# A change to a kernel

A Trainium2 kernel in raw Bass. Each change is traced through the code before it is run; then its result is given, and at the end why.

## The inputs

From the reference program:

~~~python
kernel_name = 'mk_decoder_postln_d2_seqx_r4_6eb10c'
~~~

The reference program's inputs, by name, type and shape:

~~~text
x: float32 [8, 256, 256]
ctx_1024: float32 [8, 256, 256]
fside_BxSxS2_0: float32 [8, 256, 256]
mask_BxS2_bf1: bool [8, 256]
mask_BxSxS2_ik1: int32 [8, 256, 256]
L0_attn_W: float32 [768, 256]
L0_attn_b: float32 [768]
L0_xattn_Wq: float32 [256, 256]
L0_xattn_Wk: float32 [256, 256]
L0_xattn_Wv: float32 [256, 256]
L0_xattn_Wo: float32 [256, 256]
L0_xattn_bo: float32 [256]
L0_xattn_g1: float32 [256]
L0_xattn_b1: float32 [256]
L0_xattn_g2: float32 [256]
L0_xattn_b2: float32 [256]
L0_ffn_n1_w: float32 [256]
L0_ffn_n2_w: float32 [256]
L0_ffn_wq: float32 [256, 256]
L0_ffn_wk: float32 [256, 256]
L0_ffn_wv: float32 [256, 256]
L0_ffn_wo: float32 [256, 256]
L0_ffn_qn_w: float32 [16]
L0_ffn_kn_w: float32 [16]
L0_ffn_gate_w: float32 [4, 256]
L0_ffn_e0_up: float32 [512, 256]
L0_ffn_e0_down: float32 [256, 512]
L0_ffn_e1_w1: float32 [512, 256]
L0_ffn_e1_w2: float32 [512, 256]
L0_ffn_e1_down: float32 [256, 512]
L0_ffn_e2_l1: float32 [512, 256]
L0_ffn_e2_l2: float32 [512, 512]
L0_ffn_e2_l3: float32 [512, 512]
L0_ffn_e2_l4: float32 [256, 512]
L0_ffn_e3_down: float32 [256, 256]
L0_ffn_e3_up: float32 [512, 256]
L0_ffn_e3_out: float32 [256, 512]
L1_attn_ln_w: float32 [256]
L1_attn_ln_b: float32 [256]
L1_attn_Wq: float32 [256, 256]
L1_attn_bq: float32 [256]
L1_attn_Wk: float32 [256, 256]
L1_attn_bk: float32 [256]
L1_attn_Wv: float32 [256, 256]
L1_attn_bv: float32 [256]
L1_attn_Wo: float32 [256, 256]
L1_attn_bo: float32 [256]
L1_xattn_wq_k: float32 [256, 256]
L1_xattn_wq_b: float32 [256]
L1_xattn_wk_k: float32 [256, 256]
L1_xattn_wk_b: float32 [256]
L1_xattn_wv_k: float32 [256, 256]
L1_xattn_wv_b: float32 [256]
L1_xattn_wo_k: float32 [256, 256]
L1_xattn_wo_b: float32 [256]
L1_ffn_wg: float32 [256, 8]
L1_ffn_w1: float32 [8, 256, 1024]
L1_ffn_b1: float32 [8, 1024]
L1_ffn_w2: float32 [8, 1024, 256]
L1_ffn_b2: float32 [8, 256]
~~~

## The kernel

This version passes the check below. Parts that the changes do not touch are left out, as marked.

~~~python
from contextlib import ExitStack
import numpy as np
import concourse.bass as bass
from concourse import mybir
F32 = mybir.dt.float32
F32R = mybir.dt.float32r
BF16 = mybir.dt.bfloat16
I32 = mybir.dt.int32
U32 = mybir.dt.uint32
U8 = mybir.dt.uint8
ALU = mybir.AluOpType
ACT = mybir.ActivationFunctionType
AX = mybir.AxisListType
P = 128
B, S, C = 8, 256, 256
H, D = 16, 16
CC = C // P
TT = S // P
PAIRS = H // 2
LAYERS = 5
UNITS = LAYERS * B
RING = 3
MSLOTS, ESLOTS, BANKS = 1, 1, 4
EXPERT_TILES = 8
VSTEP = 17
VROWS = 16 * VSTEP + 16
FFN, CTX = 2, 3
HID = 512
E1, DFF, CAP = 8, 1024, int(1.25 * B * S / 8)
KEEP = 192
SKIP = C - KEEP
Q_PARTS = (0, 0, 1)
K_PARTS = (0, 1, 0)
ROWS = D * len(Q_PARTS)
SHIFT = 2
# ... lines 36 to 41 stand in the diff
    def __call__(self, *label):
        key = self.name, self.known["part"], label
        self.count += self.step
        assert self.known["pass"] or not label or key not in self.known, key
        self.known[key] = self.count
        return self.sem, self.step
    def at(self, *label):
        key = self.name, self.known["part"], label
        assert not self.known["pass"] or key in self.known, key
        return self.sem, self.known.get(key, self.step)
def build(nc, t, known):
    known["part"] = "first"
    outer = ExitStack()
    with outer:
        x5_dram = nc.dram_tensor("x5_rows", [B * S, C], F32, kind="Internal").ap()
        slots_dram = nc.dram_tensor("slot_rows", [E1 * CAP, C], F32, kind="Internal").ap()
        expert_dram = nc.dram_tensor("expert_rows", [E1 * CAP, C], F32, kind="Internal").ap()
        with ExitStack() as ctx:
            attention_layers(nc, outer, ctx, t, known, x5_dram)
# ... lines 61 to 74 stand in the diff
        3: {-20: ["H"], -19: ["T"], -16: ["q"], -14: ["k"], -12: ["swap"], -10: ["xb"], -9: ["split"],
            -6: ["stack"], -4: ["v"]},
        4: {-15: ["masks"], -14: ["keys"], -13: ["T"], -10: ["q"], -9: ["xb"], -8: ["k"],
            -6: ["stack"], -5: ["turn masks"], -3: ["v"], 5: ["group"]},
    }
    AFTER = {8: ["parts", "shift"], 21: ["y0", "y1"], 23: ["yT"], 26: ["w"], 27: ["norm"]}
# ... lines 81 to 85 left out
    for u in range(UNITS):
        l, b = divmod(u, B)
        at = lambda n: PAIRS * u + n
        for where in (BEFORE[l], AFTER):
            for n, steps in where.items():
                for step in steps:
                    if not (l == 2 and step == "norm"):
                        put(at(n), ENDS if step == "parts" else OTHER, step, u, 0)
        if l == 2:
            for n, steps in EXPERT.items():
                for step in steps:
                    put(at(n), OTHER, step, u, 0)
# ... lines 98 to 110 stand in the diff
                    put(at(n), OTHER, "reload", u, kind)
        if u < B - 1:
            put(at(-10), OTHER, "x", u + 1, 0)
        if 2 <= u < 2 + EXPERT_TILES:
            put(at(3), OTHER, "expert weights", u, u - 2)
    order = []
    for at in sorted(slots):
        order += [step for _, step in sorted(slots[at], key=lambda x: x[0])]
    return order
def attention_layers(nc, outer, ctx, t, known, x5_dram):
    def sb(name, shape, dt=F32):
        return ctx.enter_context(nc.sbuf_tensor(name, shape, dt))
    def semaphore(name):
        return outer.enter_context(nc.semaphore(name))
    def signal(name, step=1):
        return Signal(name, semaphore(name), known, step)
    ident = sb("ident", [P, P])
    ident_b = sb("ident_b", [P, P], BF16)
    causal_q = sb("causal_q", [P, P], BF16)
    causal_k = sb("causal_k", [P, P], BF16)
    rope_swap = sb("rope_swap", [P, P])
    head_sum = sb("head_sum", [P, 2 * CC, 2 * H])
    head_spread = sb("head_spread", [2 * H, 2 * CC, P])
    rope_cos = sb("rope_cos", [P, S])
    rope_sin = sb("rope_sin", [P, S])
    sum_cols = sb("sum_cols", [P, 32])
# ... lines 137 to 142 left out
    WEIGHT_OF = {kind: sb(f"weight_{kind}", [P, CC, C]) for kind in "qkvw"}
# ... lines 144 to 155 left out
    HTF = sb("hTf", [P, CC, S])
    KT = [up1b[:, k, :].rearrange("p (c s) -> p c s", c=CC) for k in range(2)]
    QK = sb("qk", [P, 2, CC, S])
    CB = QK[:, 0, :, :]
    MASKS = [QK[:, n, :, :].bitcast(I32) for n in range(2)]
    TMP = sb("tmp", [P, 2, CC, S])
    SP = sb("split", [P, 4, CC * S], F32R)
    QKS = [sb(f"stack{k}", [P, PAIRS, 2, S], F32R) for k in range(RING)]
    V = [sb(f"v{k}", [P, TT, VROWS]) for k in range(RING)]
    PR = sb("probs", [P, 5, 2, TT, S])
    HID_A, HID_B = [sb(f"hidden{k}", [P, 4, S]) for k in range(2)]
    HID_C = PR[:, 4, :, :, :].rearrange("p a b c -> p (a b) c")
    O = sb("o", [P, 4, S])
    Y = sb("y", [P, TT, C])
    YT = sb("yT", [P, CC, S])
    T = [sb(f"t{k}", [P, TT, C]) for k in range(2)]
    NQ = [l2[:, k, 0:S].bitcast(BF16).rearrange("p (a s) -> p a s", a=TT) for k in range(RING)]
    NK = [l2[:, k, S:2 * S].bitcast(BF16).rearrange("p (a s) -> p a s", a=TT) for k in range(RING)]
    GP = [l3[:, k, :].rearrange("p (a s) -> p a s", a=TT) for k in range(2)]
# ... lines 175 to 177 left out
    MV = [sb(f"amv{k}", [P, TT, 2]) for k in range(4)]
    VE = [sb(f"ave{k}", [P, 3, TT]) for k in range(4)]
    RSTD = [sb(f"arstd{k}", [P, 3, TT]) for k in range(4)]
    RATIO = sb("ratio", [P, B, 2, TT])
    MX = sb("mx", [P, TT, 2, PAIRS])
    MB = sb("max_parts", [P, TT, 2, SHIFT, PAIRS])
    MT = sb("mT", [SHIFT * H, S], F32R)
    RS = sb("rs", [P, TT, H])
    NT = TMP[0:2 * H, 0, 0, :]
    GT = sb("gt", [P, 10, TT, 4])
    GM = sb("gmx", [P, 6, TT])
    MSLOT = [ctx.enter_context(nc.psum_tensor(f"mslot{i}", [P, 2, TT, S], F32)) for i in range(MSLOTS)]
    ESLOT = [ctx.enter_context(nc.psum_tensor(f"eslot{i}", [P, 2, TT, S], F32)) for i in range(ESLOTS)]
    BANK = [ctx.enter_context(nc.psum_tensor(f"bank{i}", [P, 2, S], F32)) for i in range(BANKS)]
    bank_filled = signal("bank_filled")
# ... lines 193 to 198 stand in the diff
    maxed = signal("maxed")
    dve_step = signal("dve_step")
    act_step = signal("act_step")
    pool_step = signal("pool_step")
    dve_chain = signal("dve_chain")
    pool_chain = signal("pool_chain")
# ... lines 205 to 211 left out
    stack_in = [[signal(f"stack_in{k}{c}", 16) for c in range(CC)] for k in range(RING)]
    shift_in = [[signal(f"shift_in{k}{a}", 16) for a in range(2)] for k in range(RING)]
# ... lines 214 to 217 left out
    COL = {n: i for i, n in enumerate(
# ... lines 219 to 231 left out
    values = lambda u, kt, h: V[u % RING][:, kt, VSTEP * h:VSTEP * h + 32]
    heads_of = lambda u, tt: V[u % RING][:, tt, 0:VSTEP * H].rearrange("p (h d) -> p h d", d=VSTEP)
    eps_f, eps_n = 1.1920929e-07, 1e-5
    layer = lambda u: u // B
# ... lines 236 to 242 left out
    with nc.Block() as block:
        @block.sync
        def _(sp):
            sp.dma_start(Y[:, 0, 0:P], t["causal_q"]).then_inc(consts_in, 16)
            sp.dma_start(Y[:, 1, 0:P], t["causal_k"]).then_inc(consts_in, 16)
# ... lines 248 to 251 left out
        def _(pool):
# ... lines 253 to 255 left out
            pool.memset(sum_cols[:, 0:D], 0.0)
            pool.memset(sum_cols[:, D:32], 1.0)
            for k in range(RING):
                pool.memset(V[k][:, :, :], 1.0)
        @block.vector
        def _(dve):
            for k in range(RING):
# ... lines 263 to 266 left out
            dve.tensor_copy(ident_b[:, :], ident[:, :])
            dve.tensor_copy(causal_q[:, :], Y[:, 0, 0:P])
            dve.tensor_copy(causal_k[:, :], Y[:, 1, 0:P])
    block = ctx.enter_context(nc.Block())
    ORDER = schedule()
    def bank_of(*label):
        return BANK[known.get(("bank", label), 0)]
    def mixing(u, p):
        if layer(u) == 4 and p % 2 == 0:
            return mixed.at(u, p)
        return bank_filled.at("o", u, p // 2)
    def shift_transfer(u, a):
        first, end = shift_rows(layer(u))
# ... lines 280 to 288 stand in the diff
              "down": dve_read}
    def reader(label):
        kind, u = label[:2]
        if kind == "v":
            return dve_read if layer(u) in VROW else act_read
        if kind in ("q", "k"):
            return act_read if layer(u) in (2, 3) else dve_read
        return READER[kind]
    def last_stack(u):
        return [stack_in[u % RING][c].at(u) for c in range(CC)]
    @block.tensor
    def _(pe):
        last_in_bank = [None] * BANKS
        turn_of = {"bank": 0}
        def bank(*label):
            at = turn_of["bank"] % BANKS
            turn_of["bank"] += 1
            if last_in_bank[at] is not None:
                pe.wait_ge(*reader(last_in_bank[at]).at(*last_in_bank[at]))
            last_in_bank[at] = label
            known["bank", label] = at
            return BANK[at]
        def transposes(label, src):
            ps = bank(*label)
            for c in range(CC):
                for tt in range(TT):
                    mm = pe.transpose(ps[:, c, tt * P:(tt + 1) * P], src[:, tt, c * P:(c + 1) * P], ident[:, :])
            mm.then_inc(*bank_filled(*label))
        def turn(u):
            l, b = divmod(u, B)
            if l == 0:
                pe.wait_ge(*x_in[b].at())
                transposes(("T", u), X[b])
            elif l == 4:
                pe.wait_ge(*pool_step.at("x", u - B))
                transposes(("T", u), X[b])
            else:
                pe.wait_ge(*pool_step.at("h", u))
                transposes(("T", u), HN)
        def source(u):
            l = layer(u)
            if l == 1:
                pe.wait_ge(*act_read.at("TC", u))
# ... lines 332 to 336 left out
        def project(kind, u, src):
            pe.wait_ge(*weight_in[kind].at(layer(u)))
            ps = bank(kind, u)
            for co in range(CC):
                for ci in range(CC):
                    mm = pe.matmul(ps[:, co, :], WEIGHT_OF[kind][:, ci, co * P:(co + 1) * P], src[:, ci, :],
                                   start=ci == 0, stop=ci == CC - 1)
            mm.then_inc(*bank_filled(kind, u))
        def project_rows(kind, u, src):
            pe.wait_ge(*weight_in[kind].at(layer(u)))
            ps = bank(kind, u)
            for tt in range(TT):
                for ci in range(CC):
                    mm = pe.matmul(ps[:, tt, :], src[:, ci, tt * P:(tt + 1) * P], WEIGHT_OF[kind][:, ci, :],
                                   start=ci == 0, stop=ci == CC - 1)
            mm.then_inc(*bank_filled(kind, u))
        def rotary_partners(u):
            for n, kind in enumerate(("q", "k")):
                pe.wait_ge(*act_read.at(kind, u))
                ps = bank(kind + "2", u)
                pe.matmul(ps[:, :, :], rope_swap[:, :], QK[:, n, :, :], start=True, stop=True)\
                    .then_inc(*bank_filled(kind + "2", u))
        def head_sums(u):
            ps = bank("sums", u)
            pe.wait_ge(*act_step.at("sqk", u))
            for n in range(2):
                for c in range(CC):
                    mm = pe.matmul(ps[0:2 * H, 0, :], head_sum[:, n * CC + c, :], TMP[:, n, c, :],
                                   start=n + c == 0, stop=n * CC + c == 2 * CC - 1)
            mm.then_inc(*bank_filled("sums", u))
        def spread_inverses(u):
            pe.wait_ge(*dve_step.at("inverse", u))
            for n, kind in enumerate(("q", "k")):
                ps = bank(kind + "2", u)
# ... lines 371 to 400 stand in the diff
            mm.then_inc(*max_filled(u, p))
        def turn_maxima(u):
            ps = bank("neg", u)
            pe.wait_ge(*dve_step.at("parts", u))
            for qt in range(TT):
                mm = pe.transpose(ps[0:SHIFT * H, 0, qt * P:(qt + 1) * P],
                                  MB[:, qt, :, :, :].rearrange("p a b c -> p (a b c)"), ident[:, :])
            mm.then_inc(*bank_filled("neg", u))
        def scores_for_exp(u, p):
            l = layer(u)
# ... lines 411 to 433 stand in the diff
            mm.then_inc(*exp_filled(u, p))
        def mix_four(u, g):
            l = layer(u)
            if g == 0:
                pe.wait_ge(*reader(("v", u)).at("v", u))
            ps = bank("o", u, g)
            pe.wait_ge(*exped.at(u, 2 * g + 1))
            for kt in range(TT):
                q0 = kt * P if l in CAUSAL else 0
                for j in range(4):
                    mm = pe.matmul(ps[32 * j:32 * j + 32, 0, q0:S], values(u, kt, 4 * g + j),
                                   PR[:, (2 * g + j // 2) % 4, j % 2, kt, q0:S], start=kt == 0, stop=kt == TT - 1)
            mm.then_inc(*bank_filled("o", u, g))
# ... lines 447 to 470 stand in the diff
            ps = bank("y", u, qt)
            for g in range(4):
                mm = pe.transpose(ps[:, g // 2, (g % 2) * P:(g % 2 + 1) * P], O[:, g, qt * P:(qt + 1) * P],
                                  ident[:, :])
            mm.then_inc(*bank_filled("y", u, qt))
        def expert(kind, u, w, src, kc, halves=2):
            for part in range(halves):
                ps = bank(kind, u, part)
                for j in range(2):
                    o = (2 * part + j) * P
                    for k in range(kc):
                        mm = pe.matmul(ps[:, j, :], w[:, k, o:o + P], src[:, k, :], start=k == 0, stop=k == kc - 1)
                mm.then_inc(*bank_filled(kind, u, part))
        def expert_down(u, e, src):
            ps = bank("down", u, e)
            for tt in range(TT):
                for k in range(4):
                    mm = pe.matmul(ps[:, tt, 0:KEEP], src[:, k, tt * P:(tt + 1) * P], downs[:, e, k, :],
                                   start=k == 0, stop=k == 3)
            mm.then_inc(*bank_filled("down", u, e))
        for step, u, n in ORDER:
            l = layer(u)
# ... lines 493 to 499 stand in the diff
                project("q", u, HT[u % 2])
            elif step == "k":
                project("k", u, source(u))
            elif step == "v":
                project_rows("v", u, source(u))
            elif step == "sums":
                head_sums(u)
            elif step == "spread":
# ... lines 508 to 513 stand in the diff
                turn_maxima(u)
            elif step == "exp":
                scores_for_exp(u, n)
            elif step == "mix" and l == 4:
                mix_weighted(u, n)
            elif step == "mix":
# ... lines 520 to 530 left out
            elif step == "Tf":
                pe.wait_ge(*dve_step.at("hf", u))
                transposes(("Tf", u), Y)
            elif step == "gate":
# ... lines 535 to 537 left out
                for tt in range(TT):
                    for ci in range(CC):
                        mm = pe.matmul(ps[:, tt, 0:4], HTF[:, ci, tt * P:(tt + 1) * P], gate[:, ci, :],
                                       start=ci == 0, stop=ci == CC - 1)
                mm.then_inc(*bank_filled("gate", u))
# ... lines 543 to 574 left out
    def _(act):
# ... lines 576 to 586 left out
        def read_projected(kind, u):
            n, l = "qk".index(kind), layer(u)
            act.wait_ge(*bank_filled.at(kind, u))
            ps = bank_of(kind, u)
            bias = (QB, KB)[n].get(l)
            if l in (2, 3) and u > 2 * B:
                act.wait_ge(*dve_step.at("split", u - 1))
# ... lines 594 to 603 left out
            if u >= 1:
                for c in range(CC):
                    act.wait_ge(*stack_in[(u - 1) % RING][c].at(u - 1))
            high = SP[:, 2 * n, :].rearrange("p (c t) -> p c t", c=CC)
            if bias is None:
                a = act.activation(high, ps[:, :, :], ACT.Copy)
            else:
                for c in range(CC):
                    a = act.activation(high[:, c, :], ps[:, c, :], ACT.Identity, bias=col(bias, c))
# ... lines 613 to 622 stand in the diff
            if l in CAUSAL:
                for kt in range(TT):
                    e = act.activation(PR[:, k, :, kt, kt * P:S], ps[:, :, kt, kt * P:S], ACT.Exp, scale=0.25)
            else:
                e = act.activation(PR[:, k, :, :, :].rearrange("p a k q -> p (a k q)"),
                                   ps[:, :, :, :].rearrange("p a k q -> p (a k q)"), ACT.Exp, scale=0.25)
            e.then_inc(*exped(u, p))
        def hidden(kind, u, dst, func, through, halves=2):
            if through is not None:
                act.wait_ge(*through)
            for part in range(halves):
                act.wait_ge(*bank_filled.at(kind, u, part))
                act.activation(dst[:, 2 * part:2 * part + 2, :], bank_of(kind, u, part)[:, :, :], func)\
                   .then_inc(*act_read(kind, u, part))
        free = {k: None for k in range(4)}
        for step, u, n in ORDER:
            l = layer(u)
            if step == "T":
                read_turned("T", u, HT[u % 2], GAIN.get(l))
            elif step == "TC":
                read_turned("TC", u, KT[u % 2], ("g2", "b2"))
            elif step in ("q", "k"):
                read_projected(step, u)
            elif step == "v" and l not in VROW:
                act.wait_ge(*bank_filled.at("v", u))
                for tt in range(TT):
                    a = act.activation(heads_of(u, tt)[:, :, 0:D],
                                       bank_of("v", u)[:, tt, :].rearrange("p (h d) -> p h d", d=D), ACT.Copy)
                a.then_inc(*act_read("v", u))
            elif step == "sums":
                act.wait_ge(*bank_filled.at("sums", u))
                act.activation(NT, bank_of("sums", u)[0:2 * H, 0, :], ACT.Sqrt,
                               bias=eps_col[0:2 * H, :], scale=1.0 / D).then_inc(*act_read("sums", u))
            elif step == "shift":
                if u >= 1:
                    for a in range(2):
                        act.wait_ge(*shift_in[(u - 1) % RING][a].at(u - 1))
                act.wait_ge(*bank_filled.at("neg", u))
                act.activation(MT[:, :], bank_of("neg", u)[0:SHIFT * H, 0, :], ACT.Copy)\
                   .then_inc(*act_read("neg", u))
                act.wait_ge(*act_read.at("neg", u))
# ... lines 664 to 670 stand in the diff
            elif step == "yT" and l > 0:
                read_turned("yT", u, YT, None)
            elif step == "Tf":
                read_turned("Tf", u, HTF, GAIN["f"])
            elif step == "route":
                act.wait_ge(*dve_step.at("gate_sub", u))
# ... lines 677 to 692 left out
    def _(dve):
# ... lines 694 to 696 left out
        def statistics(k, src, label, mean_square):
# ... lines 698 to 706 left out
            a.then_inc(*dve_step("stat", *label))
# ... lines 708 to 721 left out
        def read_values(u):
# ... lines 723 to 726 left out
            if l == 4 and u < 4 * B + RING:
                dve.wait_ge(*pool_step.at("v_zeros", u))
# ... lines 729 to 744 left out
        def split(u):
            l = layer(u)
            full = [QK[:, n, :, :].rearrange("p a b -> p (a b)") for n in range(2)]
            for c in range(CC):
                dve.wait_ge(*stack_in[(u - 1) % RING][c].at(u - 1))
            for n, kind in enumerate("qk"):
                dve.wait_ge(*dve_read.at(kind + "2", u))
                if l == 3:
                    dve.wait_ge(*pool_step.at("cos" + kind, u))
                    then(dve.tensor_tensor(QK[:, n, :, :], QK[:, n, :, :], TMP[:, n, :, :], ALU.add))
                dve.tensor_copy(SP[:, 2 * n, :], full[n]).then_inc(*dve_step("high " + kind, u))
            for n, kind in enumerate("qk"):
                dve.wait_ge(*dve_step.at("high " + kind, u))
                a = dve.tensor_tensor(SP[:, 2 * n + 1, :], full[n], SP[:, 2 * n, :], ALU.subtract)
            a.then_inc(*dve_step("split", u))
        def maximum(u, p):
            l = layer(u)
            if p == 0 and u >= 1:
                dve.wait_ge(*dve_step.at("parts", u - 1))
# ... lines 764 to 770 left out
            a.then_inc(*maxed(u, p))
        def maxima_parts(u):
            m = MX[:, :, :, :].rearrange("p q a h -> p (q a) h")
            high, low = [MB[:, :, :, j, :].rearrange("p q a h -> p (q a) h") for j in range(2)]
            dve.wait_ge(*maxed.at(u, PAIRS - 1))
            then(dve.tensor_scalar(high.bitcast(F32R), m, -1.0, None, ALU.mult))
            dve.scalar_tensor_tensor(out=low.bitcast(F32R), in0=m, scalar=-1.0, in1=high, op0=ALU.mult, op1=ALU.subtract)\
               .then_inc(*dve_step("parts", u))
        def outputs(u, qt):
            dve.wait_ge(*bank_filled.at("y", u, qt))
# ... lines 781 to 783 left out
            dve.tensor_tensor(dst, ps[:, :, 0:D], RS[:, qt, :].unsqueeze(2).to_broadcast([P, H, D]), ALU.mult)\
               .then_inc(*dve_read("y", u, qt))
        def residual(u):
            l, b = divmod(u, B)
            t_, x_ = T[u % 2][:, :, :], X[b][:, :, :]
            if u >= 2:
                dve.wait_ge(*pool_step.at("x", u - 2))
# ... lines 791 to 800 left out
            else:
                dve.wait_ge(*pool_step.at("xb", u))
                dve.tensor_tensor(t_, ps[:, :, :], x_, ALU.add).then_inc(*dve_read("w", u))
            dve.wait_ge(*dve_read.at("w", u))
        def routing(u):
# ... lines 806 to 824 left out
            then(dve.tensor_tensor(g(8), g(1), wide(4), ALU.mult))
            then(dve.tensor_tensor(g(8), g(8), g(7), ALU.mult))
            then(dve.tensor_reduce(m(5), g(8), AX.X, ALU.add))
            then(dve.tensor_scalar(m(5), m(5), 1e-8, None, ALU.add))
            then(dve.reciprocal(m(5), m(5)))
            then(dve.tensor_tensor(g(9), g(8), wide(5), ALU.mult))
        def read_gate(u):
            dve.wait_ge(*bank_filled.at("gate", u))
            dve.tensor_scalar(GT[:, 2, :, :], bank_of("gate", u)[:, :, 0:4], 3.4028235e38, -3.4028235e38,
# ... lines 834 to 836 left out
            dve.tensor_tensor(GT[:, 0, :, :], GT[:, 2, :, :],
                              GM[:, 0, :].unsqueeze(2).to_broadcast([P, TT, 4]), ALU.subtract)\
               .then_inc(*dve_step("gate_sub", u))
        def add_expert(u, e):
            dve.wait_ge(*bank_filled.at("down", u, e))
            ps = bank_of("down", u, e)
            for tt in range(TT):
                acc = T[u % 2][:, tt, SKIP:C]
                a = dve.scalar_tensor_tensor(out=acc, in0=ps[:, tt, 0:KEEP], scalar=GT[:, 9, tt, e:e + 1], in1=acc,
                                             op0=ALU.mult, op1=ALU.add)
            a.then_inc(*dve_read("down", u, e))
# ... lines 848 to 861 stand in the diff
                read_values(u)
            elif step == "sums":
                dve.wait_ge(*act_read.at("sums", u))
                dve.reciprocal(NT, NT).then_inc(*dve_step("inverse", u))
            elif step == "spread":
                normalise_heads(u)
# ... lines 868 to 870 left out
                split(u)
            elif step == "max":
                maximum(u, n)
            elif step == "parts":
                maxima_parts(u)
            elif step == "weight":
# ... lines 877 to 883 stand in the diff
            elif step == "y1":
                outputs(u, 1)
            elif step == "w":
                residual(u)
                statistics(u % 2, T[u % 2], (u,), l == 2)
            elif step == "scaled":
                dve.wait_ge(*pool_step.at("rstd", u))
                for tt in range(TT):
                    a = dve.tensor_scalar(Y[:, tt, :], T[u % 2][:, tt, :], RSTD[u % 2][:, 0, tt:tt + 1], None, ALU.mult)
                a.then_inc(*dve_step("hf", u))
                dve.wait_ge(*dve_step.at("hf", u))
                then(dve.tensor_tensor(T[u % 2][:, :, :], T[u % 2][:, :, :], X[b][:, :, :], ALU.add))
# ... lines 896 to 899 left out
            elif step == "e1b":
                for part in range(2):
# ... lines 902 to 904 left out
                    dve.tensor_tensor(hid, bank_of("e1b", u, part)[:, :, :], hid, ALU.mult)\
# ... lines 906 to 911 left out
    def _(pool):
# ... lines 913 to 915 left out
        def inverse_roots(k, label, eps, again=None):
            pool.wait_ge(*dve_step.at("stat", *label))
            a = pool.tensor_scalar(VE[k][:, 0, :], MV[k][:, :, 1], eps, None, ALU.add)
            n = 1
            if again is not None:
                pool.tensor_scalar(VE[k][:, 1, :], MV[k][:, :, 1], 1.0 + again, eps * again, ALU.mult, ALU.add)
                a = pool.tensor_scalar(VE[k][:, 2, :], MV[k][:, :, 1], eps, None, ALU.add)
                n = 3
            then(a)
            pool.tensor_tensor(RSTD[k][:, 0:n, :], VE[k][:, 0:n, :], powers[:, 0:n, :], ALU.pow)\
                .then_inc(*pool_step("rstd", *label))
        def centred(k, u, label, again):
            b = u % B
            pool.wait_ge(*pool_step.at("rstd", *label))
            if again:
                pool.tensor_copy(RATIO[:, b, :, :], RSTD[k][:, 1:3, :])
            for tt in range(TT):
                a = pool.tensor_scalar(X[b][:, tt, :], T[u % 2][:, tt, :], MV[k][:, tt, 0:1], RSTD[k][:, 0, tt:tt + 1],
                                       ALU.subtract, ALU.mult)
# ... lines 935 to 942 stand in the diff
                    for c in range(CC):
                        pool.wait_ge(*stack_in[(u - 1) % RING][c].at(u - 1))
                pool.tensor_scalar(m_row[:, :], mr_u8[:, :], -LOW, LOW, ALU.mult, ALU.add)\
                    .then_inc(*pool_step("m_row", u))
            elif step == "H":
                pool.wait_ge(*pool_step.at("x", u - B))
                if u > B:
                    pool.wait_ge(*bank_filled.at("T", u - 1))
                for tt in range(TT):
                    a = pool.tensor_scalar(HN[:, tt, :], X[b][:, tt, :], RATIO[:, b, 0, tt:tt + 1],
                                           RATIO[:, b, 1, tt:tt + 1], ALU.mult, ALU.mult)
                a.then_inc(*pool_step("h", u))
            elif step == "swap":
                for k, kind in enumerate(("q", "k")):
                    pool.wait_ge(*bank_filled.at(kind + "2", u))
                    qk = QK[:, k, :, :]
                    pool.tensor_tensor(qk, qk, rope_cos[:, :].unsqueeze(1).to_broadcast([P, CC, S]), ALU.mult)\
                        .then_inc(*pool_step("cos" + kind, u))
            elif step == "xb":
                if l == 4:
                    pool.wait_ge(*bank_filled.at("T", u))
                else:
                    pool.wait_ge(*pool_step.at("h", u))
                x_ = X[b][:, :, :]
                if l == 3:
                    then(pool.tensor_tensor(x_, x_, x_, ALU.add))
                pool.wait_ge(*row_in[1].at(l))
                b_ = rows[:, 1, :].unsqueeze(1).to_broadcast([P, TT, C])
                pool.tensor_tensor(x_, x_, b_, ALU.add).then_inc(*pool_step("xb", u))
            elif step == "turn masks":
                pool.wait_ge(*mask_in.at(u, 1))
                for dst, src in ((NQ, MASKS[0]), (NK, MASKS[1])):
                    a = pool.tensor_scalar(dst[u % RING], src, 4.0e9, -4.0e9, ALU.mult, ALU.add)
                a.then_inc(*pool_step("nk", u))
                if u < 4 * B + RING:
                    pool.wait_ge(*bank_filled.at("o", u - RING, PAIRS // 2 - 1))
                    for tt in range(TT):
                        a = pool.memset(heads_of(u, tt)[:, :, D:VSTEP], 0.0)
                    a.then_inc(*pool_step("v_zeros", u))
            elif step == "weight":
# ... lines 983 to 989 stand in the diff
                    inverse_roots(u % 2, (u,), eps_f)
                else:
                    inverse_roots(u % 2, (u,), eps_n, {0: eps_n, 1: eps_f}.get(l))
            elif step == "norm":
                centred(u % 2, u, (u,), l in (0, 1))
            elif step == "normf":
# ... lines 996 to 998 left out
    def _(sp):
        flat = "b p t c -> (b p) t c"
        def stack(u):
            l, k = layer(u), u % RING
            if u >= RING:
                sp.wait_ge(*exp_filled.at(u - RING, PAIRS - 1))
            for j, (a, b) in enumerate(zip(Q_PARTS, K_PARTS)):
                if j == 0 and l in (2, 3):
                    sp.wait_ge(*dve_step.at("high q", u))
                    sp.wait_ge(*dve_step.at("high k", u))
# ... lines 1009 to 1011 left out
                elif j == 1 and l in (2, 3):
                    sp.wait_ge(*dve_step.at("split", u))
# ... lines 1014 to 1025 left out
            for c in range(CC):
                ones = QKS[k][HALF * (c + 1) - 1:HALF * (c + 1), :, 1, :].bitcast(F32)
                row = slice(HALF * c + ROWS, HALF * c + ROWS + 1)
                if l == 1:
                    if u < B + RING:
                        sp.dma_start(QKS[k][row, :, 0, :].bitcast(F32), ones).then_inc(*stack_in[k][c]())
                    sp.wait_ge(*pool_step.at("m_row", u))
# ... lines 1033 to 1047 left out
        for step, u, n in ORDER:
# ... lines 1049 to 1051 left out
            elif step == "context":
                if u > B:
                    sp.wait_ge(*bank_filled.at("TC", u - 1))
                sp.dma_start(CB, t["ctx"][b:b + 1].rearrange(flat)).then_inc(*ctx_in(u))
            elif step == "mask":
                if u > B:
                    sp.wait_ge(*pool_step.at("m_row", u - 1))
                sp.dma_start(mr_u8[:, :], t["m_rows"][b:b + 1].rearrange("b o t -> (b o) t")).then_inc(*m_in(u))
            elif step == "masks":
                if u == 4 * B:
                    sp.wait_ge(*dve_step.at("split", u - 1))
                else:
                    sp.wait_ge(*pool_step.at("nk", u - 1))
                sp.dma_start(MASKS[0], t["mask"][b:b + 1].rearrange(flat)).then_inc(*mask_in(u, 0))
# ... lines 1066 to 1072 left out
            elif step == "group":
                if u >= 4 * B + 2:
                    sp.wait_ge(*dve_step.at("weighted", u - 2, PAIRS - 1))
                    sp.wait_ge(*pool_step.at("weighted", u - 2, PAIRS - 1))
                sp.dma_start(GP[u % 2], t["gpT"][b:b + 1].rearrange(flat)).then_inc(*group_in[u % 2](u))
            elif step == "stack":
                stack(u)
            elif step == "shift":
                sp.wait_ge(*act_read.at("neg", u))
                sp.dma_start(*shift_transfer(u, 1)).then_inc(*shift_in[u % RING][1](u))
# ... lines 1083 to 1088 left out
            elif step == "xb" and b == B - 1 and l in (1, 3):
                sp.wait_ge(*pool_step.at("xb", u))
# ... lines 1091 to 1095 left out
            elif step == "out":
                sp.wait_ge(*pool_step.at("x", u))
# ... lines 1098 to 1104 left out
def routed_mixture(nc, ctx, t, known, x5_dram, slots_dram, expert_dram):
    def sb(name, shape, dt=F32):
        return ctx.enter_context(nc.sbuf_tensor(name, shape, dt))
    def signal(name, step=1):
        return Signal(name, ctx.enter_context(nc.semaphore(name)), known, step)
    G = B * S // P
# ... lines 1111 to 1148 left out
    rstd = sb("rstd2", [P, G])
    half = sb("neg_half2", [P, G])
    BANK = [ctx.enter_context(nc.psum_tensor(f"pbank{i}", [P, 512], F32)) for i in range(8)]
# ... lines 1152 to 1182 left out
    UPS = [BANK[k] for k in range(2, 5)]
    DOWNS = [BANK[k] for k in range(5, 8)]
# ... lines 1185 to 1214 left out
    TURN = [BANK[k] for k in (0, 1, 5, 6)]
    def logits(pe, n):
        pe.wait_ge(*turned_by(n).at(n))
        for k in range(2):
            g = 2 * n + k
            for ci in range(CC):
                mm = pe.matmul(BANK[2][:, g * E1:(g + 1) * E1], xt[:, n % 4, ci, k * P:(k + 1) * P], wg[:, ci, :],
                               start=ci == 0, stop=ci == CC - 1)
        mm.then_inc(*pe_logits(n))
# ... lines 1224 to 1226 left out
    def _(pe):
        pe.wait_ge(*const_in.at("b2"))
        for n in range(G // 2):
# ... lines 1230 to 1232 left out
            for c in range(CC):
                for k in range(2):
                    mm = pe.transpose(TURN[n % 4][:, (2 * c + k) * P:(2 * c + k + 1) * P],
                                      x5[:, 2 * n + k, c * P:(c + 1) * P], ident[:, :])
            mm.then_inc(*pe_turned(n))
# ... lines 1238 to 1245 left out
        for n in range(ST // 2):
# ... lines 1247 to 1250 left out
            for c in range(CC):
                for k in range(2):
                    mm = pe.transpose(TURN[n % 4][:, (2 * c + k) * P:(2 * c + k + 1) * P],
                                      rows[:, 2 * n + k, c * P:(c + 1) * P], ident[:, :])
            mm.then_inc(*pe_rows(n))
# ... lines 1256 to 1260 left out
        for e in range(E1):
# ... lines 1262 to 1264 left out
            for f in range(FC):
                if ups >= 3:
                    pe.wait_ge(*act_up.at(*divmod(ups - 3, FC)))
# ... lines 1268 to 1270 left out
                for ci in range(CC):
                    mm = products(UPS[ups % 3][:, 0:CAP], (w1_high[:, ci, fs], w1_low[:, ci, fs]),
                                  (xs_high[:, ci, at], xs_low[:, ci, at]), ci == 0, ci == CC - 1)
                mm.then_inc(*pe_up(e, f))
# ... lines 1275 to 1278 left out
            for j, (c0, m) in enumerate(CH):
                if e >= 1:
                    pe.wait_ge(*dve_down.at(e - 1, j))
                for f in range(FC):
                    if j == 0:
                        pe.wait_ge(*dve_hid.at(e, f))
                    mm = products(DOWNS[j][0:m, 0:C], (hid_high[e % 2][:, f, c0:c0 + m],
                                                      hid_low[e % 2][:, f, c0:c0 + m]),
                                  (w2_high[:, f, :], w2_low[:, f, :]), f == 0, f == FC - 1)
                mm.then_inc(*pe_down(e, j))
    @block.scalar
    def _(act):
# ... lines 1291 to 1310 left out
        for e in range(E1):
            for f in range(FC):
# ... lines 1313 to 1315 left out
                if e * FC + f >= 3:
                    act.wait_ge(*dve_hid.at(*divmod(e * FC + f - 3, FC)))
# ... lines 1318 to 1325 left out
    def _(dve):
# ... lines 1327 to 1347 left out
        dve.tensor_tensor(L(0), L(2), wide(0), ALU.subtract).then_inc(*dve_done("sub"))
# ... lines 1349 to 1376 left out
        def weights_low(name, e):
            low, high, full = {"w1": (w1_low, w1_high, w1), "w2": (w2_low, w2_high, w2)}[name]
            dve.wait_ge(*act_high.at(name, e))
            dve.tensor_tensor(low[:, :, :], full[:, :, :], high[:, :, :], ALU.subtract).then_inc(*dve_low(name, e))
        weights_low("w1", 0)
        weights_low("w2", 0)
        for n in range(ST // 2):
            dve.wait_ge(*act_rows.at(n))
            at = slice(2 * n * P, (2 * n + 2) * P)
            dve.tensor_tensor(xs_low[:, :, at], TURN[n % 4][:, :].rearrange("p (a b) -> p a b", a=CC),
                              xs_high[:, :, at], ALU.subtract).then_inc(*dve_rows(n))
        for e in range(E1):
            for f in range(FC):
                dve.wait_ge(*act_up.at(e, f))
                dve.tensor_tensor(hid_low[e % 2][:, f, :], hid[:, (e * FC + f) % 3, :], hid_high[e % 2][:, f, :],
                                  ALU.subtract).then_inc(*dve_hid(e, f))
# ... lines 1393 to 1402 left out
        def normalised(k):
            dve.wait_ge(*pool_done.at("rstd", k))
# ... lines 1405 to 1425 left out
    def _(pool):
# ... lines 1427 to 1443 left out
        for k in range(4):
# ... lines 1445 to 1449 left out
            pool.tensor_tensor(rstd[:, four], ve[:, four], half[:, four], ALU.pow).then_inc(*pool_done("rstd", k))
# ... lines 1451 to 1486 left out
    out["mask"] = ahead(tiles(m))
# ... lines 1488 to 1522 left out
def kernel(**inputs):
# ... lines 1524 to 1526 left out
    known = {"pass": False}
# ... lines 1528 to 1532 left out
~~~

## The check

Each version is built for the chip and then run in the instruction-level simulator with its race detector on. The run must end, and the outputs must be finite and agree with the reference within bounds. A version can fail by a data race, a semaphore race, a deadlock, NaN or inf, wrong values, a read of memory that it has not written, or a refusal by the build. The simulator fills memory that was never written with NaN and refuses most reads of bytes that still belong to an earlier tile.

## Change 1, to the kernel above

~~~diff
--- before.py
+++ after.py
@@ -36,6 +36,7 @@
 HALF = P // 2
 LOW = -1.0e30
 CAUSAL = (0, 2)
+MASKED = (0, 2, 4)
 class Signal:
     def __init__(self, name, sem, known, step=1):
         self.name, self.sem, self.known, self.step, self.count = name, sem, known, step, 0
@@ -61,14 +62,14 @@
         known["part"] = "routed"
         with ExitStack() as ctx:
             routed_mixture(nc, ctx, t, known, x5_dram, slots_dram, expert_dram)
-ENDS, EXP, MAX, WEIGHT, OTHER, MIX = range(6)
+ENDS, MASK, EXP, MAX, WEIGHT, OTHER, MIX = range(7)
 def schedule():
     slots = {}
     def put(at, rank, *step):
         slots.setdefault(at, []).append((rank, step))
     BEFORE = {
         0: {-13: ["T"], -10: ["q"], -8: ["k"], -6: ["stack"], -4: ["v"]},
-        1: {-17: ["context"], -14: ["centre"], -13: ["H"], -12: ["T"], -11: ["TC"], -10: ["q", "mask"], -9: ["xb"],
+        1: {-17: ["context"], -14: ["context sums"], -13: ["H", "centre"], -12: ["T"], -11: ["TC"], -10: ["q", "mask"], -9: ["xb"],
             -8: ["k"], -6: ["mask row", "stack"], -4: ["v"]},
         2: {-20: ["H"], -19: ["T"], -16: ["q"], -14: ["k"], -13: ["sums"], -11: ["spread"], -9: ["split"],
             -6: ["stack"], -4: ["v"]},
@@ -98,13 +99,18 @@
         if l == 4:
             put(at(28), OTHER, "out", u, 0)
         for p in range(PAIRS):
+            if l in MASKED:
+                put(at(p), MASK, "max mask", u, p)
+                put(at(11 + p), MASK, "exp mask", u, p)
             put(at(p), MAX, "max", u, p)
             put(at(11 + p), EXP, "exp", u, p)
             if l == 4:
                 put(at(11 + p), WEIGHT, "weight", u, p)
-                put(at(13 + p), MIX, "mix", u, p)
+                put(at(12 + p), MIX, "mix", u, p)
             elif p % 2 == 1:
                 put(at(12 + p), MIX, "mix", u, p)
+        if l == 4:
+            put(at(12 + PAIRS), MIX, "mix", u, PAIRS)
         if b == B - 1 and l + 1 < LAYERS:
             for kind, n in LAST[l].items():
                 if (l, kind) != (0, "w"):
@@ -193,6 +199,7 @@
     max_filled = signal("max_filled")
     exp_filled = signal("exp_filled")
     mixed = signal("mixed")
+    summed = signal("summed")
     act_read = signal("act_read")
     dve_read = signal("dve_read")
     exped = signal("exped")
@@ -280,9 +287,9 @@
         return (QKS[u % RING][HALF * a + first:HALF * a + end, :, 0, :].bitcast(F32),
                 MT[a * SHIFT * PAIRS:(a + 1) * SHIFT * PAIRS, :].bitcast(F32))
     def weighted_free(u, p):
-        if p >= 2:
-            return mixing(u, p - 2)
-        return mixing(u - 1, PAIRS - 2 + p) if layer(u - 1) == 4 else mixing(u - 1, PAIRS - 1)
+        if p >= 3:
+            return mixing(u, p - 3)
+        return mixing(u - 1, PAIRS - 3 + p) if layer(u - 1) == 4 else mixing(u - 1, PAIRS - 1)
     READER = {"T": act_read, "TC": act_read, "neg": act_read, "sums": act_read, "q2": dve_read, "k2": dve_read, "o": act_read,
               "y": dve_read, "yT": act_read, "w": dve_read, "Tf": act_read, "gate": dve_read, "e0": act_read, "e1a": act_read,
               "e1b": dve_read, "e2a": act_read, "e2b": act_read, "e2c": act_read, "e3a": act_read, "e3b": act_read,
@@ -371,30 +378,50 @@
                 for c in range(CC):
                     mm = pe.matmul(ps[:, c, :], head_spread[:, n * CC + c, :], NT, start=True, stop=True)
                 mm.then_inc(*bank_filled(kind + "2", u))
+        def slot_for_max(u, p):
+            n = PAIRS * u + p
+            if n >= MSLOTS:
+                pe.wait_ge(*maxed.at(*divmod(n - MSLOTS, PAIRS)))
+        def slot_for_exp(u, p):
+            n = PAIRS * u + p
+            if n >= ESLOTS:
+                pe.wait_ge(*exped.at(*divmod(n - ESLOTS, PAIRS)))
+        def mask_for_max(u, p):
+            l = layer(u)
+            if l == 4 and p == 0:
+                pe.wait_ge(*pool_step.at("nk", u))
+            slot_for_max(u, p)
+            ps = MSLOT[(PAIRS * u + p) % MSLOTS]
+            for a in range(2):
+                if l == 4:
+                    pe.matmul(ps[:, a, :, :], ident_b[:, :], NQ[u % RING][:, :, :], start=True, stop=False)
+                else:
+                    for qt in range(TT):
+                        pe.matmul(ps[:, a, qt, qt * P:(qt + 1) * P], ident_b[:, :], causal_q[:, :],
+                                  start=qt == 0, stop=False, skip_group_check=True)
+        def mask_for_exp(u, p):
+            l = layer(u)
+            slot_for_exp(u, p)
+            ps = ESLOT[(PAIRS * u + p) % ESLOTS]
+            for a in range(2):
+                if l == 4:
+                    pe.matmul(ps[:, a, :, :], ident_b[:, :], NK[u % RING][:, :, :], start=True, stop=False)
+                else:
+                    for kt in range(TT):
+                        pe.matmul(ps[:, a, kt, kt * P:(kt + 1) * P], ident_b[:, :], causal_k[:, :],
+                                  start=kt == 0, stop=False, skip_group_check=True)
         def scores_for_max(u, p):
             l = layer(u)
             if p == 0:
                 for c in range(CC):
                     pe.wait_ge(*stack_in[u % RING][c].at(u))
-                if l == 4:
-                    pe.wait_ge(*pool_step.at("nk", u))
-            n = PAIRS * u + p
-            if n >= MSLOTS:
-                pe.wait_ge(*maxed.at(*divmod(n - MSLOTS, PAIRS)))
-            ps = MSLOT[n % MSLOTS]
-            heads = (2 * p, 2 * p + 1)
+            if l not in MASKED:
+                slot_for_max(u, p)
+            ps = MSLOT[(PAIRS * u + p) % MSLOTS]
             k = shift_rows(l)[0]
-            if l in CAUSAL:
-                for a in range(2):
-                    for qt in range(TT):
-                        pe.matmul(ps[:, a, qt, qt * P:(qt + 1) * P], ident_b[:, :], causal_q[:, :],
-                                  start=qt == 0, stop=False, skip_group_check=True)
-            elif l == 4:
-                for a in range(2):
-                    pe.matmul(ps[:, a, :, :], ident_b[:, :], NQ[u % RING][:, :, :], start=True, stop=False)
             for qt in range(TT):
                 m = (qt + 1) * P if l in CAUSAL else S
-                for a, h in enumerate(heads):
+                for a, h in enumerate((2 * p, 2 * p + 1)):
                     mm = pe.matmul(ps[:, a, qt, 0:m], queries(u, h, k)[:, qt * P:(qt + 1) * P],
                                    keys(u, h, k)[:, 0:m], start=l in (1, 3), stop=l in (1, 3) or qt == TT - 1,
                                    skip_group_check=l in CAUSAL)
@@ -411,23 +438,13 @@
             if p == 0:
                 pe.wait_ge(*shift_in[u % RING][0].at(u))
                 pe.wait_ge(*shift_in[u % RING][1].at(u))
-            n = PAIRS * u + p
-            if n >= ESLOTS:
-                pe.wait_ge(*exped.at(*divmod(n - ESLOTS, PAIRS)))
-            ps = ESLOT[n % ESLOTS]
-            heads = (2 * p, 2 * p + 1)
+            if l not in MASKED:
+                slot_for_exp(u, p)
+            ps = ESLOT[(PAIRS * u + p) % ESLOTS]
             k = shift_rows(l)[1]
-            if l in CAUSAL:
-                for a in range(2):
-                    for kt in range(TT):
-                        pe.matmul(ps[:, a, kt, kt * P:(kt + 1) * P], ident_b[:, :], causal_k[:, :],
-                                  start=kt == 0, stop=False, skip_group_check=True)
-            elif l == 4:
-                for a in range(2):
-                    pe.matmul(ps[:, a, :, :], ident_b[:, :], NK[u % RING][:, :, :], start=True, stop=False)
             for kt in range(TT):
                 q0 = kt * P if l in CAUSAL else 0
-                for a, h in enumerate(heads):
+                for a, h in enumerate((2 * p, 2 * p + 1)):
                     mm = pe.matmul(ps[:, a, kt, q0:S], keys(u, h, k)[:, kt * P:(kt + 1) * P],
                                    queries(u, h, k)[:, q0:S], start=l in (1, 3), stop=l in (1, 3) or kt == TT - 1,
                                    skip_group_check=l in CAUSAL)
@@ -447,24 +464,27 @@
         def mix_weighted(u, p):
             if p == 0:
                 pe.wait_ge(*reader(("v", u)).at("v", u))
-            if p % 2 == 0:
-                bank("o", u, p // 2)
-            ps = bank_of("o", u, p // 2)
-            pe.wait_ge(*exped.at(u, p))
-            rows_of = [32 * (2 * (p % 2) + a) for a in range(2)]
+            if p < PAIRS:
+                if p % 2 == 0:
+                    bank("o", u, p // 2)
+                pe.wait_ge(*exped.at(u, p))
+            if p > 0:
+                pe.wait_ge(*dve_step.at("weighted", u, p - 1))
+                pe.wait_ge(*pool_step.at("weighted", u, p - 1))
             for kt in range(TT):
-                for a, r in enumerate(rows_of):
-                    pe.matmul(ps[r:r + 32, 0, :], sum_cols[:, :], PR[:, p % 3, a, kt, :], start=kt == 0, stop=False)
-            pe.wait_ge(*dve_step.at("weighted", u, p))
-            pe.wait_ge(*pool_step.at("weighted", u, p))
-            for kt in range(TT):
-                for a, r in enumerate(rows_of):
-                    mm = pe.matmul(ps[r:r + 32, 0, :], values(u, kt, 2 * p + a), PR[:, 3 + p % 2, a, kt, :],
-                                   start=False, stop=kt == TT - 1)
-            if p % 2 == 0:
-                mm.then_inc(*mixed(u, p))
-            else:
-                mm.then_inc(*bank_filled("o", u, p // 2))
+                for a in range(2):
+                    if p < PAIRS:
+                        r = 32 * (2 * (p % 2) + a)
+                        sums = pe.matmul(bank_of("o", u, p // 2)[r:r + 32, 0, :], sum_cols[:, :],
+                                         PR[:, p % 2, a, kt, :], start=kt == 0, stop=False)
+                    if p > 0:
+                        r = 32 * (2 * ((p - 1) % 2) + a)
+                        mm = pe.matmul(bank_of("o", u, (p - 1) // 2)[r:r + 32, 0, :], values(u, kt, 2 * p - 2 + a),
+                                       PR[:, 2 + (p - 1) % 3, a, kt, :], start=False, stop=kt == TT - 1)
+            if p > 0:
+                mm.then_inc(*(bank_filled("o", u, (p - 1) // 2) if p % 2 == 0 else mixed(u, p - 1)))
+            if p < PAIRS:
+                sums.then_inc(*summed(u, p))
         def turn_outputs(u, qt):
             if qt == 0:
                 pe.wait_ge(*act_read.at("o", u, PAIRS // 2 - 1))
@@ -493,7 +513,7 @@
             if step == "T":
                 turn(u)
             elif step == "TC":
-                pe.wait_ge(*dve_step.at("hc", u))
+                pe.wait_ge(*pool_step.at("hc", u))
                 transposes(("TC", u), CB)
             elif step == "q":
                 pe.wait_ge(*act_read.at("T", u))
@@ -508,6 +528,10 @@
                 spread_inverses(u)
             elif step == "swap":
                 rotary_partners(u)
+            elif step == "max mask":
+                mask_for_max(u, n)
+            elif step == "exp mask":
+                mask_for_exp(u, n)
             elif step == "max":
                 scores_for_max(u, n)
             elif step == "shift":
@@ -613,10 +637,14 @@
             a.then_inc(*act_read(kind, u))
         def exponentials(u, p):
             l = layer(u)
-            k = p % 3 if l == 4 else p % 4
+            k = p % 2 if l == 4 else p % 4
             if free[k] is not None:
-                act.wait_ge(*mixing(*free[k]))
-            free[k] = (u, p)
+                for through in free[k]:
+                    act.wait_ge(*through)
+            if l == 4:
+                free[k] = [summed.at(u, p), dve_step.at("weighted", u, p), pool_step.at("weighted", u, p)]
+            else:
+                free[k] = [mixing(u, p)]
             n = PAIRS * u + p
             act.wait_ge(*exp_filled.at(u, p))
             ps = ESLOT[n % ESLOTS]
@@ -664,7 +692,8 @@
                 act.dma_start(*shift_transfer(u, 0)).then_inc(*shift_in[u % RING][0](u))
             elif step == "exp":
                 exponentials(u, n)
-            elif step == "mix" and n % 2 == 1:
+            elif step == "mix" and (n % 2 == 1 if l < 4 else n in (2, 4, 6, 8)):
+                n = n if l < 4 else n - 1
                 act.wait_ge(*bank_filled.at("o", u, n // 2))
                 act.activation(O[:, n // 2, :], bank_of("o", u, n // 2)[:, 0, :], ACT.Copy)\
                    .then_inc(*act_read("o", u, n // 2))
@@ -848,14 +877,11 @@
             dve.wait_ge(*dve_read.at("down", u, e))
         for step, u, n in ORDER:
             l, b = divmod(u, B)
-            if step == "centre":
+            if step == "context sums":
                 dve.wait_ge(*ctx_in.at(u))
+                if u > B:
+                    dve.wait_ge(*pool_step.at("hc", u - 1))
                 statistics(CTX, CB, ("c", u), False)
-                dve.wait_ge(*pool_step.at("rstd", "c", u))
-                for tt in range(TT):
-                    a = dve.tensor_scalar(CB[:, tt, :], CB[:, tt, :], MV[CTX][:, tt, 0:1], RSTD[CTX][:, 0, tt:tt + 1],
-                                          ALU.subtract, ALU.mult)
-                a.then_inc(*dve_step("hc", u))
             elif step in ("q", "k") and l in (0, 1, 4):
                 low_part(step, u)
             elif step == "v" and l in VROW:
@@ -877,7 +903,7 @@
                 dve.wait_ge(*exped.at(u, n))
                 dve.wait_ge(*group_in[u % 2].at(u))
                 dve.wait_ge(*weighted_free(u, n))
-                dve.tensor_tensor(PR[:, 3 + n % 2, 0, :, :], PR[:, n % 3, 0, :, :], GP[u % 2], ALU.mult)\
+                dve.tensor_tensor(PR[:, 2 + n % 3, 0, :, :], PR[:, n % 2, 0, :, :], GP[u % 2], ALU.mult)\
                    .then_inc(*dve_step("weighted", u, n))
             elif step == "y0":
                 outputs(u, 0)
@@ -935,8 +961,14 @@
             a.then_inc(*pool_step("x", u))
         for step, u, n in ORDER:
             l, b = divmod(u, B)
-            if step == "centre":
+            if step == "context sums":
                 inverse_roots(CTX, ("c", u), eps_n)
+            elif step == "centre":
+                pool.wait_ge(*pool_step.at("rstd", "c", u))
+                for tt in range(TT):
+                    a = pool.tensor_scalar(CB[:, tt, :], CB[:, tt, :], MV[CTX][:, tt, 0:1], RSTD[CTX][:, 0, tt:tt + 1],
+                                           ALU.subtract, ALU.mult)
+                a.then_inc(*pool_step("hc", u))
             elif step == "mask row":
                 pool.wait_ge(*m_in.at(u))
                 if u > B:
@@ -983,7 +1015,7 @@
                 pool.wait_ge(*exped.at(u, n))
                 pool.wait_ge(*group_in[u % 2].at(u))
                 pool.wait_ge(*weighted_free(u, n))
-                pool.tensor_tensor(PR[:, 3 + n % 2, 1, :, :], PR[:, n % 3, 1, :, :], GP[u % 2], ALU.mult)\
+                pool.tensor_tensor(PR[:, 2 + n % 3, 1, :, :], PR[:, n % 2, 1, :, :], GP[u % 2], ALU.mult)\
                     .then_inc(*pool_step("weighted", u, n))
             elif step == "w":
                 if l == 2:
~~~

### Trace

1. Hunks in order.
 - `MASKED = (0, 2, 4)` is added.
 - A rank `MASK` goes between `ENDS` and `EXP`; layer 1 splits `centre` into `context sums` (-14) and `centre` (-13).
 - New steps `max mask` and `exp mask`. The layer 4 mix moves from slot 13+p to 12+p, with an extra mix n=8 at slot 20.
 - New semaphore `summed`.
 - `weighted_free` looks back 3 pairs instead of 2.
 - Mask matmuls leave the score functions for functions of their own (MSLOT, ESLOT).
 - `mix_weighted` is software-pipelined: sums of p together with values of p-1. Probabilities use PR[p%2], weighted ones PR[2+p%3].
 - PE `TC` waits on the pool; new mask branches are added.
 - ACT `free` holds lists; the `o` read in layer 4 comes at n = 2, 4, 6, 8.
 - DVE drops the centring and waits for the previous `hc`; its weight indices change.
 - Pool takes the centring; its weight indices change.

2. Mask hoist. MSLOT is [P, 2, TT, S] fp32, 4 KiB, two banks, one per head `a`. Does another group clear its bits between mask and scores? The matmuls between them go to ESLOT or BANK tensors. MSLOT, ESLOT and four BANKs take 2+2+4 = 8 banks, all disjoint. `slot_for_max` waits for `maxed` of pair n-1, whose DVE step is one slot earlier. At p=0 of layer 4, `pool_step.at("nk", u)` precedes the NQ read, and NK is covered by the same wait, earlier on PE. In layers 1 and 3 the slot wait remains under `if l not in MASKED`. Closed.

3. Context centring. DVE takes statistics of CB; the pool forms `rstd` after `stat`, then centres after `pool_step.at("rstd", "c", u)`. TC waits for `pool_step.at("hc", u)`. Could MV[CTX] be overwritten before the pool reads it? DVE waits for `hc` of u-1 first when u > B. The next context DMA waits for `bank_filled.at("TC", u - 1)`, which follows `hc` of u-1. The pool operands are SBUF. Closed.

4. Increments of the new mix. For p=0 only `summed(u,0)`. For p=1, `mixed(u,0)` and `summed(u,1)`. For p=2, `bank_filled("o",u,0)` and `summed(u,2)`. For p=8, `bank_filled("o",u,3)`. `mixing` asks for `mixed` at even p and `bank_filled` at odd p, which agrees. Sums at p=1 start quadrants 2 and 3 while values of p=0 accumulate in quadrants 0 and 1. The Trainium skill's PSUM page says on trn2 a starting matmul clears bits only in the quadrants it writes within its bank, so the accumulation holds.

5. PR[0] and PR[1]. `exponentials(u,p)` waits for `summed`, DVE `weighted` and pool `weighted` of the pair two back. For (33,0) that is (32,6); 8 is even, so the parity carries across units. At the entry to layer 4, PR[0] waits for the layer 3 group with p=4. Closed.

6. PR[2..4]. Does `weighted_free` name the previous user? Within a unit p-3 shares the residue. Across units, (u,0) writes PR[2]. In u-1 the pairs 5, 6, 7 use PR[4], PR[2], PR[3]. The wait for (u,0) is `mixing(u - 1, PAIRS - 3 + p)` = mixing(u-1,5), but the last reader of PR[2] is the values matmul of pair 6, in mix n=7 at slot 8(u-1)+19 = 8u+11, rank MIX. Weight (u,0) sits at 8u+11 too, rank WEIGHT. `exped(u,0)` needs nothing on PE later than `exp` (u,0), which PE issues before that mix. Nothing orders the write of PR[2] after the read: a data race, first at u=33. For u=32 the wait is mixing(31,7), the whole previous unit. Slot of the race: 8·33+11 = 275.

7. Does the program get that far? The `o` bank is now allocated at mix n=2g (slot 12+2g), and its `bank_filled` comes at n=2g+2 (slot 14+2g). Formerly these were slots 13+2g and 14+2g. `bank()` rotates over 4 banks and waits for the reader of the label that held the bank.
 Take u=32, base slot 256:
 - slot 268, MIX, n=0: `bank("o",32,0)`, turn t.
 - slot 269, OTHER: `v` of unit 34, since 8·34-3 = 269, and `y0`, `y1` of unit 31, since 8·31+21 = 269. These call for `bank("v",34)`, `bank("y",31,0)` and `bank("y",31,1)`: turns t+1, t+2, t+3, in whatever order.
 - slot 269, MIX, n=1: p is odd, so no allocation; it fills `mixed(32,0)`.
 - slot 270, OTHER: `q` of unit 35, since 8·35-10 = 270. `project` calls `bank("q",35)`: turn t+4, the same bank as `("o",32,0)`.

8. What does turn t+4 wait for? `pe.wait_ge(*reader(last_in_bank[at]).at(*last_in_bank[at]))` with label ("o",32,0); `READER` gives `act_read`. ACT makes that increment in its branch for n=2, after `act.wait_ge(*bank_filled.at("o", u, n // 2))` with n set to 1, i.e. `bank_filled("o",32,0)`. PE produces that in mix n=2, `if p % 2 == 0`, at slot 270 rank MIX, behind `q` rank OTHER on the same queue. PE waits for ACT, and ACT waits for a PE instruction queued behind PE's wait.

9. Could the count be met otherwise? `act_read` is incremented only by ACT in its program order, and the awaited value is recorded at precisely that label's increment. ACT cannot pass its wait, so the value is never reached. Could the allocation count be lower? The `y` bank is taken on each call of `turn_outputs` (`ps = bank("y", u, qt)`). The calls for y0 and y1 are among left-out PE lines, but the DVE waits for `bank_filled.at("y", u, qt)` for both. `project` and `project_rows` each take one bank. Any further unseen allocation would only bring the collision earlier.

10. Did the older placement escape? `o` was taken at slot 269 MIX, after v, y0 and y1, with only `q` between it and the filling mix at slot 270. One turn is below four, which agrees with the passing version. The moved mix creates the cycle.

11. Ranking. The wait cycle is met at slot 270 in unit 32 on every schedule, because it depends only on program order and semaphore counts. The PR[2] race belongs to unit 33, slot 275, after the stop. The masks and the centring close. The forecast is a deadlock: PE stops at the bank for `q` of unit 35, while ACT waits for the first `o` group of unit 32.

Verdict before the run: it deadlocks (chance of passing: 3 in 100).

### Result

The version deadlocked.

~~~text
DeadlockException: Deadlock detected!
simulate(): machine quiescent with 21 timeline(s) still parked — deadlock:
  Core 0: ACT waits for PE, PE waits for ACT.
  Core 0: ACT is stuck at I-12419 (EventSemaphore, just before kernel.py:636): bank_filled (Sem100) is 628 and must be >= 629. PE I-8351 (Matmult, kernel.py:349) would add 1, but comes 3 instructions after I-8348, where PE is stuck; 91 more instructions would add to it.
  Core 0: PE is stuck at I-8348 (Matmult, kernel.py:349): act_read (Sem105) is 434 and must be >= 436. ACT I-12421 (Activation, kernel.py:636) would add 1, but comes 2 instructions after I-12419, where ACT is stuck; 61 more instructions would add to it.
  Core 0: PL is stuck at I-16793 (EventSemaphore, just before kernel.py:1018): exped (Sem107) is 260 and must be >= 261. ACT I-12428 (Activation, kernel.py:655) would add 1, but comes 6 instructions after I-12419, where ACT is stuck; 59 more instructions would add to it.
  Core 0: DVE is stuck at I-15563 (EventSemaphore, just before kernel.py:748): bank_filled (Sem100) is 628 and must be >= 629. PE I-8351 (Matmult, kernel.py:349) would add 1, but comes 3 instructions after I-8348, where PE is stuck; 91 more inst
~~~

## Trying a fix

Steps 7 and 8 found it: PE wants `act_read` 436, `("o",32,0)`; ACT stops earlier, before 435, at `bank_filled` 629, `("q",35)`. The first pipelined group would meet its bank again too. The window must shrink; step 6's cross-unit map also needs mending. The message is cut.

~~~diff
--- before.py
+++ after.py
@@ -107,5 +107,5 @@
             if l == 4:
                 put(at(11 + p), WEIGHT, "weight", u, p)
-                put(at(12 + p), MIX, "mix", u, p)
+                put(at(13 + p), MIX, "mix", u, p)
             elif p % 2 == 1:
                 put(at(12 + p), MIX, "mix", u, p)
@@ -290,5 +290,5 @@
         if p >= 3:
             return mixing(u, p - 3)
-        return mixing(u - 1, PAIRS - 3 + p) if layer(u - 1) == 4 else mixing(u - 1, PAIRS - 1)
+        return mixing(u - 1, PAIRS - 3 + (p + 1) % 3) if layer(u - 1) == 4 else mixing(u - 1, PAIRS - 1)
     READER = {"T": act_read, "TC": act_read, "neg": act_read, "sums": act_read, "q2": dve_read, "k2": dve_read, "o": act_read,
               "y": dve_read, "yT": act_read, "w": dve_read, "Tf": act_read, "gate": dve_read, "e0": act_read, "e1a": act_read,
~~~

Each `o` group now sees at most three further allocations before it is filled. Mix 8 stays in slot 20, behind mix 7 and before `y0`. Weights 0, 1 and 2 wait for pairs 6, 7 and 5, the true last users. The new risk is a cycle through those later waits: weight 0 at slot 8u+11 awaits mix 7 at 8u+12. The printed PE steps between need nothing behind it; left-out waits are the remaining doubt. Chance of passing: 87 in 100.

The patched version passed the check.

The passing run confirms the two hunks together; neither was tested alone, and the patched version was not run on a chip. The patch cures the cycle. It gives up the mix's earlier slot, though sums still run beside the previous pair's values. "The window must shrink" is wrong: groups 0 to 2 are still filled two mixes after their bank is taken. The patch moves that window one slot later, so that `v`, `y0` and `y1` fall before group 0's bank is taken. "The first pipelined group would meet its bank again too" names no second case, since group 0 is the one in the messages. By recount the second case is group 1, whose bank `("o", u, 2)` would reclaim in mix n=4, before that mix fills group 1; this count takes one bank for `yT`, whose PE lines are left out.

## Why change 1 failed

The deciding rule comes from the code: a wait never ends if its increment depends on an instruction behind that wait on the same queue. Before the change, a bank taken in mix n=2g was filled in the next mix, one slot later, so fewer than `BANKS` allocations fell between. The change fills it two mixes later, and for group 0 of unit 32 the fourth allocation after its own, `bank("q", 35)`, comes before that fill. A chip would hang too: the Trainium skill's page on debugging hangs lists unsatisfiable semaphore waits (not run).

The trace in hindsight. The real cause was reached; steps 7 and 8 decided it. One detail is false. Step 11 says "ACT waits for the first `o` group of unit 32": ACT stands earlier, at its read of q. Step 8 likewise missed that this read comes first, so two `act_read` counts are missing, not one. Step 9 leaned on left-out PE lines for y0 and y1; the stop supports it. The second fault, step 6's PR[2] race, recounts correctly; the patched version names the true last users, but the race itself was never run.

To carry over. When a multi-step fill of a rotating PSUM bank is stretched or moved, count every allocation on the same queue between taking the bank and its last fill; if the count reaches the number of banks, the reuse wait stands ahead of the fill it needs.
